# A change to a kernel

A Trainium2 kernel in Tile for eight cores. Each change is traced through the code before it is run; then its result is given, and at the end why.

## The inputs

From the reference program:

~~~python
kernel_name = 'mk_seq_preln_d1_jaxref_r8_2951e1'
_drawn_inputs = setup_float32
def setup_float32(seed: int=0):
    np.random.seed(seed)
    _w = jnp.asarray
    def _L0_attn_setup():
        import jax, jax.numpy as jnp
        import numpy as np
        DIM = 128
        HEADS = 16
        DIM_HEAD = 64
        SCALE = 16.0
        EPS = 1e-05
        def layernorm(x, g):
            mean = jnp.mean(x, axis=-1, keepdims=True)
            var = jnp.var(x, axis=-1, keepdims=True)
            return (x - mean) * jax.lax.rsqrt(var + EPS) * g
        def l2norm(t):
            return t / jnp.maximum(jnp.linalg.norm(t, axis=-1, keepdims=True), 1e-12)
        key = jax.random.key(0)
        ks = jax.random.split(key, 5)
        inner = HEADS * DIM_HEAD
        x = jax.random.normal(ks[0], (2, 256, DIM), dtype=jnp.float32)
        Wq = jax.random.normal(ks[1], (inner, DIM), dtype=jnp.float32) * 0.02
        Wkv = jax.random.normal(ks[2], (2 * DIM_HEAD, DIM), dtype=jnp.float32) * 0.02
        Wout = jax.random.normal(ks[3], (DIM, inner), dtype=jnp.float32) * 0.02
        g1 = jnp.ones((DIM,), dtype=jnp.float32)
        g2 = jnp.ones((DIM,), dtype=jnp.float32)
        return {'x': x, 'g1': g1, 'Wq': Wq, 'Wkv': Wkv, 'Wout': Wout, 'g2': g2}
    _L0_attn_in = _L0_attn_setup()
    def _L0_ffn_setup():
        import jax, jax.numpy as jnp
        import numpy as np
        import math
        N_EXP = 8
        TOP_K = 2
        CAPACITY_FACTOR = 1.25
        def _capacity(num_tokens):
            cap = math.floor(TOP_K * CAPACITY_FACTOR * num_tokens / N_EXP)
            cap += cap % 2
            return int(cap)
        key = jax.random.key(0)
        k1, k2, k3, k4 = jax.random.split(key, 4)
        B, C, d = (4, 128, 128)
        x = jax.random.normal(k1, (B, C, d), dtype=jnp.float32)
        w_g = jax.random.normal(k2, (d, N_EXP), dtype=jnp.float32) * 0.02
        c_fc = jax.random.normal(k3, (N_EXP, d, 4 * d), dtype=jnp.float32) * 0.02
        c_proj = jax.random.normal(k4, (N_EXP, 4 * d, d), dtype=jnp.float32) * 0.02
        return {'x': x, 'w_g': w_g, 'c_fc': c_fc, 'c_proj': c_proj}
    _L0_ffn_in = _L0_ffn_setup()
    _d = {'L0_attn_x': _L0_attn_in['x'], 'L0_attn_g1': _L0_attn_in['g1'], 'L0_attn_Wq': _L0_attn_in['Wq'], 'L0_attn_Wkv': _L0_attn_in['Wkv'], 'L0_attn_Wout': _L0_attn_in['Wout'], 'L0_attn_g2': _L0_attn_in['g2'], 'L0_ffn_w_g': _L0_ffn_in['w_g'], 'L0_ffn_c_fc': _L0_ffn_in['c_fc'], 'L0_ffn_c_proj': _L0_ffn_in['c_proj']}
    _x0 = _d['L0_attn_x']
    _d['L0_attn_x'] = jax.random.normal(jax.random.fold_in(jax.random.key(0), 1), (8, 512, 128), dtype=_x0.dtype)
    del _x0
    return _d
def setup_float32(seed=0):
    import zlib
    import numpy as np
    out = dict(_drawn_inputs(seed))
    spreads = {'L0_attn_g1': (1.0, 0.2), 'L0_attn_g2': (1.0, 0.2)}
    factors = {}
    for name, (base, spread) in spreads.items():
        noise = np.random.default_rng([zlib.crc32(name.encode()), seed]).standard_normal(out[name].shape)
        drawn = base * np.exp(spread * noise) if base else spread * noise
        out[name] = jnp.asarray(drawn.astype(out[name].dtype))
    for name, factor in factors.items():
        out[name] = (out[name] * factor).astype(out[name].dtype)
    return out
def setup_inputs():
    return {k: jnp.asarray(v).astype(jnp.bfloat16) for k, v in setup_float32(0).items()}
~~~

## The kernel

This version passes the check below. Lines that stand in the diff are not repeated here, as marked.

~~~python
import numpy as np
import ml_dtypes
from concourse import mybir
# ... lines 4 to 33 stand in the diff
    pid = nc.sync.partition_id()
# ... lines 35 to 289 stand in the diff
~~~

## The check

Each version is built for the chip and then run in the instruction-level simulator with its race detector on. The run must end, and the outputs must be finite and agree with the reference within bounds. A version can fail by a data race, a semaphore race, a deadlock, NaN or inf, wrong values, a read of memory that it has not written, or a refusal by the build. The simulator fills memory that was never written with NaN and refuses most reads of bytes that still belong to an earlier tile. Tile gives a tile its slot at its first write; tiles of one tag take their slots in the order in which the code first writes them, while other ready work may be reordered; a deadlock over slots is found when the kernel is built. The race detector takes semaphore waits and drains, with what follows from them, as order. Queue order serves between TensorE's matmuls and transposes, except in the row-tile case below; on another engine it does not order a compute instruction's write after an earlier compute instruction's read, whatever the distance. It also counts as data races, when nothing orders them, two engines on one PSUM bank and 32-partition quadrant, reads included; two matmuls from different row tiles of one tiling mode into one bank and quadrant; and two Pool instructions in which different Q7 cores both read or both write the same 16 partitions, the cores being counted from each operand's start partition. A wait on an engine's compute instruction covers its earlier compute instructions. Most reads of SBUF or PSUM bytes last written under another tensor's name are refused, padding included.

## Change 1, to the kernel above

~~~diff
--- before.py
+++ after.py
@@ -4,30 +4,39 @@
 import concourse.bass as bass
 BF = mybir.dt.bfloat16
 F32 = mybir.dt.float32
+I32 = mybir.dt.int32
+U32 = mybir.dt.uint32
 AF = mybir.ActivationFunctionType
 OP = mybir.AluOpType
 AX = mybir.AxisListType
 EPS = 1e-5
 CAP = 1280.0
 G8 = [list(range(8))]
+S32 = float(2.0 ** 32)
+LN2 = float(np.log(2.0))
+ORDER = (3, 2, 1, 0)
 def input_shard_spec():
     return {"L0_attn_x": (("core_a", "core_b", "hbm"), None, None)}
-def _consts():
+def _sel():
+    sel = np.zeros((32, 8, 128))
+    for h in range(16):
+        for k in (h, 16 + h):
+            sel[k, h // 2, (h % 2) * 64:(h % 2) * 64 + 64] = 1
+    return sel.reshape(32, 1024).astype(ml_dtypes.bfloat16)
+def _ctab():
     p = np.arange(128)
     ident = np.eye(128)
     tri = (p[None, :] >= p[:, None]).astype(np.float32)
     ones = np.ones((128, 128))
+    bd = (p[:, None] // 64 == p[None, :] // 64).astype(np.float32)
     bo = (p[:, None] // 64 == np.arange(2)[None, :]).astype(np.float32)
-    sel = np.zeros((128, 8, 128))
-    for h in range(16):
-        sel[h, h // 2, (h % 2) * 64:(h % 2) * 64 + 64] = 1
-        sel[16 + h, h // 2, (h % 2) * 64:(h % 2) * 64 + 64] = 1
-    return np.concatenate([ident, tri, ones, sel.reshape(128, 1024), bo], 1).astype(ml_dtypes.bfloat16)
+    return np.concatenate([ident, tri, ones, bd, bo], 1).astype(ml_dtypes.bfloat16)
 def kernel(tc, ins, outs):
     nc = tc.nc
     x = ins["L0_attn_x"]
     out = outs[0]
-    ctab = nc.inline_tensor(_consts(), name="ctab")
+    ctab = nc.inline_tensor(_ctab(), name="ctab")
+    seltab = nc.inline_tensor(_sel(), name="seltab")
     c = np.arange(8)
     lt = np.repeat((c[None, :] < c[:, None]).astype(np.float32)[:, :, None], 128, 2)
     lttab = nc.inline_tensor(lt, name="lttab")
@@ -35,255 +44,406 @@
     with (
         tc.sbuf_pool(name="cst", bufs=1) as cst,
         tc.sbuf_pool(name="wrk", bufs=2) as wrk,
-        tc.psum_pool(name="ps2", bufs=2) as ps2,
-        tc.psum_pool(name="ps1", bufs=4) as ps1,
+        tc.psum_pool(name="pss", bufs=2) as pss,
+        tc.psum_pool(name="psv", bufs=1) as psv,
+        tc.psum_pool(name="psm", bufs=2) as psm,
+        tc.manual_schedule(),
     ):
-        xs = cst.tile([128, 4, 128], BF, name="xs")
-        nc.sync.dma_start(out=xs[:], in_=x[0].rearrange("(b p) d -> p b d", p=128))
-        C = cst.tile([128, 1410], BF, name="C")
-        nc.scalar.dma_start(out=C[:], in_=ctab[:, :])
-        wq = cst.tile([128, 8, 128], BF, name="wq")
-        nc.sync.dma_start(out=wq[:], in_=ins["L0_attn_Wq"][:, :].rearrange("(c p) d -> p c d", p=128))
-        wkv = cst.tile([128, 128], BF, name="wkv")
-        nc.scalar.dma_start(out=wkv[:], in_=ins["L0_attn_Wkv"][:, :])
-        g1 = cst.tile([128, 1], BF, name="g1")
-        nc.gpsimd.dma_start(out=g1[:], in_=ins["L0_attn_g1"][:].unsqueeze(1))
-        wo = cst.tile([128, 1024], BF, name="wo")
-        nc.gpsimd.dma_start(out=wo[:], in_=ins["L0_attn_Wout"][:, :])
-        g2 = cst.tile([128, 128], BF, name="g2")
-        nc.gpsimd.dma_start(out=g2[:], in_=ins["L0_attn_g2"][:].partition_broadcast(128))
-        wg = cst.tile([128, 8], BF, name="wg")
-        nc.gpsimd.dma_start(out=wg[:], in_=ins["L0_ffn_w_g"][:, :])
-        L0 = cst.tile([8, 128], F32, name="L0")
-        nc.sync.dma_start(out=L0[:], in_=lttab[bass.ds(pid, 1)].rearrange("a c m -> (a c) m"))
-        fc = cst.tile([128, 8, 512], BF, name="fc")
-        nc.sync.dma_start(out=fc[:], in_=ins["L0_ffn_c_fc"][:, :, :].rearrange("e d f -> d e f"))
-        pj = cst.tile([128, 8, 4, 128], BF, name="pj")
-        nc.sync.dma_start(out=pj[:], in_=ins["L0_ffn_c_proj"][:, :, :].rearrange("e (p c) d -> p e c d", c=4))
-        nc.scalar.preload_act_table_set("natural_log_exp_and_others")
-        ident = C[:, 0:128]
-        tri = C[:, 128:256]
-        ones = C[:, 256:384]
-        sel = C[0:32, 384:1408].rearrange("p (a b) -> p a b", a=8)
-        bo = C[:, 1408:1410]
-        ones8 = cst.tile([8, 128], F32, name="ones8")
-        nc.vector.memset(ones8[:], 1.0)
-        g1f = cst.tile([128, 1], F32, name="g1f")
-        nc.vector.tensor_copy(g1f[:], g1[:])
-        def bank(shape, dt, name):
-            return ps1.tile(shape, dt, name=name, tag="b1")
-        wqT = cst.tile([128, 8, 128], BF, name="wqT")
-        woT = cst.tile([128, 8, 128], BF, name="woT")
-        kvT = cst.tile([128, 128], BF, name="kvT")
-        for src, dst in ((lambda i: wq[:, i, :], wqT), (lambda i: wo[:, i * 128:(i + 1) * 128], woT)):
-            t = bank([128, 8, 128], BF, "wt")
-            for i in range(8):
-                nc.tensor.transpose(t[:, i, :], src(i), ident)
-            nc.vector.tensor_copy(dst[:], t[:])
-        t = bank([128, 128], BF, "wt2")
-        nc.tensor.transpose(t[:], wkv[:], ident)
-        nc.vector.tensor_copy(kvT[:], t[:])
-        def ln_stats(src, blks, name, fold):
-            st = wrk.tile([128, blks, 6], F32, name=name + "s")
-            mv = wrk.tile([128, blks, 2], F32, name=name + "m")
-            for b in range(blks):
-                nc.vector.bn_stats(st[:, b, :], src(b))
-                nc.vector.bn_aggr(mv[:, b, :], st[:, b, :])
-            r = wrk.tile([128, blks], F32, name=name + "r")
-            if fold:
-                nc.vector.tensor_scalar(r[:], mv[:, :, 1], 1.0 + EPS, EPS * EPS, OP.mult, OP.add)
-            else:
-                nc.vector.tensor_scalar(r[:], mv[:, :, 1], EPS, None, OP.add)
-            nc.scalar.activation(r[:], r[:], AF.Ln)
-            nc.scalar.activation(r[:], r[:], AF.Exp, scale=-0.5)
-            return mv, r
-        mv, r = ln_stats(lambda b: xs[:, b, :], 4, "l0", True)
-        xn = wrk.tile([128, 4, 128], BF, name="xn")
-        for b in range(4):
-            nc.vector.tensor_scalar(xn[:, b, :], xs[:, b, :], mv[:, b, 0:1], r[:, b:b + 1], OP.subtract, OP.mult)
-        t = bank([128, 4, 128], BF, "xnt")
-        for b in range(4):
-            nc.tensor.transpose(t[:, b, :], xn[:, b, :], ident)
-        xnT = cst.tile([128, 4, 128], BF, name="xnT")
-        nc.vector.tensor_scalar(xnT[:], t[:], g1f[:], None, OP.mult)
-        kp = bank([128, 4, 128], F32, "kp")
-        for b in range(4):
-            nc.tensor.matmul(kp[:, b, :], lhsT=xnT[:, b, :], rhs=kvT[:], start=True, stop=True)
-        va = cst.tile([128, 4, 65], BF, name="va")
-        nc.vector.memset(va[:, :, 64:65], 1.0)
-        nc.vector.tensor_copy(va[:, :, 0:64], kp[:, :, 64:128])
-        ks = wrk.tile([128, 4, 64], F32, name="ks")
-        nc.scalar.activation(ks[:], kp[:, :, 0:64], AF.Square)
-        kss = wrk.tile([128, 4], F32, name="kss")
-        nc.vector.tensor_reduce(kss[:], ks[:], AX.X, OP.add)
-        S32 = float(2.0 ** 32)
-        bq = cst.tile([128, 2], F32, name="bq")
-        nc.vector.memset(bq[:, 0:1], 16.0 * float(np.log(2.0)))
-        nc.vector.memset(bq[:, 1:2], 20.0 * float(np.log(2.0)))
-        def rnorm(dst, src, pre, bcol):
-            nc.vector.tensor_scalar(dst, src, pre, 1e-24, OP.mult, OP.max)
-            nc.scalar.activation(dst, dst, AF.Ln, scale=S32)
-            nc.scalar.activation(dst, dst, AF.Exp, scale=-0.5, bias=bq[:, bcol:bcol + 1])
-        kr = wrk.tile([128, 4], F32, name="kr")
-        rnorm(kr[:], kss[:], 1.0, 0)
-        kn = wrk.tile([128, 4, 2, 64], BF, name="kn")
-        for b in range(4):
-            for u in range(2):
-                nc.vector.tensor_scalar(kn[:, b, u, :], kp[:, b, 0:64], kr[:, b:b + 1], None, OP.mult)
-        t = bank([128, 4, 128], BF, "knt")
-        for b in range(4):
-            nc.tensor.transpose(t[:, b, :], kn[:, b].rearrange("p a d -> p (a d)"), ident)
-        kT = cst.tile([128, 4, 128], BF, name="kT")
-        nc.vector.tensor_copy(kT[:], t[:])
-        x1 = cst.tile([128, 4, 128], F32, name="x1")
-        x2T = cst.tile([128, 4, 128], BF, name="x2T")
-        lg = cst.tile([128, 4, 8], F32, name="lg")
-        for i in (3, 2, 1, 0):
-            qT = wrk.tile([128, 8, 128], BF, name="qT")
-            sq = wrk.tile([128, 8, 128], BF, name="sq")
-            for g in range(2):
-                qp = bank([128, 4, 128], F32, "qp")
-                for u in range(4):
-                    nc.tensor.matmul(qp[:, u, :], lhsT=wqT[:, 4 * g + u, :], rhs=xnT[:, i, :], start=True, stop=True)
-                nc.scalar.activation(sq[:, 4 * g:4 * g + 4, :], qp[:], AF.Square)
-                nc.vector.tensor_copy(qT[:, 4 * g:4 * g + 4, :], qp[:])
-            ss = bank([128, 16], F32, "ss")
-            for u in range(8):
-                nc.tensor.matmul(ss[:, 2 * u:2 * u + 2], lhsT=sq[:, u, :], rhs=bo, start=True, stop=True)
-            rq = wrk.tile([128, 16], F32, name="rq")
-            rnorm(rq[:], ss[:], 256.0, 1)
-            rr = wrk.tile([128, 32], BF, name="rr")
-            nc.vector.tensor_copy(rr[:, 0:16], rq[:])
-            nc.vector.tensor_tensor(rr[:, 16:32], rq[:], rr[:, 0:16], OP.subtract)
-            t = bank([32, 128], BF, "rrt")
-            nc.tensor.transpose(t[:], rr[:], ident)
-            rT = wrk.tile([32, 128], BF, name="rT")
-            nc.vector.tensor_copy(rT[:], t[:])
-            qn = wrk.tile([128, 8, 128], BF, name="qn")
-            for g in range(2):
-                rb = bank([128, 4, 128], F32, "rb")
-                for u in range(4):
-                    nc.tensor.matmul(rb[:, u, :], lhsT=sel[:, 4 * g + u, :], rhs=rT[:], start=True, stop=True)
-                nc.vector.tensor_tensor(qn[:, 4 * g:4 * g + 4, :], qT[:, 4 * g:4 * g + 4, :], rb[:], OP.mult)
-            pT = wrk.tile([128, 4, 2, 2, 4, 128], BF, name="pT")
-            for j in range(i + 1):
-                for g in range(2):
-                    s = ps2.tile([128, 2, 512], F32, name="s", tag="s")
-                    for par in range(2):
-                        lo = 64 * par
-                        nc.tensor.matmul(
-                            s[:, par, :], lhsT=kT[lo:lo + 64, j, :],
-                            rhs=qn[lo:lo + 64, 4 * g:4 * g + 4, :].rearrange("p a t -> p (a t)"),
-                            start=True, stop=True)
-                    nc.scalar.activation(pT[:, j, g].rearrange("p a b t -> p (a b t)"),
-                                         s[:].rearrange("p a n -> p (a n)"), AF.Exp, scale=16.0)
-                    if j == i:
-                        nc.gpsimd.affine_select(
-                            out=pT[:, j, g].rearrange("p a b t -> p (a b) t"),
-                            in_=pT[:, j, g].rearrange("p a b t -> p (a b) t"),
-                            pattern=[[0, 8], [1, 128]], compare_op=OP.is_ge, fill=0.0,
-                            base=0, channel_multiplier=-1)
-            on = wrk.tile([128, 16, 64], BF, name="on")
-            for h0, nh in ((0, 6), (6, 6), (12, 4)):
-                pv = bank([128, 6, 65], F32, "pv")
-                for h in range(h0, h0 + nh):
-                    pr, par = h // 2, h % 2
-                    for j in range(i + 1):
-                        nc.tensor.matmul(pv[:, h - h0, :], lhsT=pT[:, j, pr // 4, par, pr % 4, :],
-                                         rhs=va[:, j, :], start=(j == 0), stop=(j == i))
-                rz = wrk.tile([128, 6, 1], F32, name="rz")
-                nc.vector.reciprocal(rz[:, 0:nh, :], pv[:, 0:nh, 64:65])
-                nc.vector.tensor_tensor(on[:, h0:h0 + nh, :], pv[:, 0:nh, 0:64],
-                                        rz[:, 0:nh, :].to_broadcast([128, nh, 64]), OP.mult)
-            t = bank([128, 8, 128], BF, "ont")
-            onf = on[:].rearrange("p h d -> p (h d)")
-            for u in range(8):
-                nc.tensor.transpose(t[:, u, :], onf[:, u * 128:(u + 1) * 128], ident)
-            oT = wrk.tile([128, 8, 128], BF, name="oT")
-            nc.vector.tensor_copy(oT[:], t[:])
-            ao = bank([128, 128], F32, "ao")
-            for u in range(8):
-                nc.tensor.matmul(ao[:], lhsT=oT[:, u, :], rhs=woT[:, u, :], start=(u == 0), stop=(u == 7))
-            mv, r = ln_stats(lambda b: ao[:], 1, "l1", False)
-            tt = wrk.tile([128, 128], F32, name="tt")
-            nc.vector.scalar_tensor_tensor(tt[:], ao[:], mv[:, 0, 0:1], g2[:], OP.subtract, OP.mult)
-            nc.vector.scalar_tensor_tensor(x1[:, i, :], tt[:], r[:, 0:1], xs[:, i, :], OP.mult, OP.add)
-            mv, r = ln_stats(lambda b: x1[:, i, :], 1, "l2", False)
-            x2 = wrk.tile([128, 128], BF, name="x2")
-            nc.vector.tensor_scalar(x2[:], x1[:, i, :], mv[:, 0, 0:1], r[:, 0:1], OP.subtract, OP.mult)
-            t = bank([128, 128], BF, "x2t")
-            nc.tensor.transpose(t[:], x2[:], ident)
-            nc.vector.tensor_copy(x2T[:, i, :], t[:])
-            t = bank([128, 8], F32, "lgp")
-            nc.tensor.matmul(t[:], lhsT=x2T[:, i, :], rhs=wg[:], start=True, stop=True)
-            nc.vector.tensor_copy(lg[:, i, :], t[:])
-        m8 = cst.tile([128, 4, 8], F32, name="m8")
-        mk = cst.tile([128, 4, 2, 8], BF, name="mk")
-        for b in range(4):
-            nc.vector.max(m8[:, b, :], lg[:, b, :])
-            for k in range(2):
-                nc.vector.tensor_scalar(mk[:, b, k, :], lg[:, b, :], m8[:, b, k:k + 1], None, OP.is_equal)
-        pr2 = cst.tile([128, 4, 2], F32, name="pr2")
-        e2 = wrk.tile([128, 4], F32, name="e2")
-        nc.vector.tensor_tensor(e2[:], m8[:, :, 1], m8[:, :, 0], OP.subtract)
-        nc.scalar.activation(e2[:], e2[:], AF.Exp)
-        den = wrk.tile([128, 4], F32, name="den")
-        nc.vector.tensor_scalar(den[:], e2[:], 1.0, None, OP.add)
-        nc.vector.reciprocal(pr2[:, :, 0], den[:])
-        nc.vector.tensor_tensor(pr2[:, :, 1], e2[:], pr2[:, :, 0], OP.mult)
+        call = cst.tile([8, 16], F32, name="call")
+        every = [cst.tile([128, 8, 128], BF, name=f"every{b}") for b in range(4)]
+        _body(tc, nc, ins, x, out, ctab, seltab, lttab, pid, cst, wrk, pss, psv, psm, call, every)
+def _body(tc, nc, ins, x, out, ctab, seltab, lttab, pid, cst, wrk, pss, psv, psm, call, every):
+    V, S, P, T, Y = nc.vector, nc.scalar, nc.gpsimd, nc.tensor, nc.sync
+    def bank(shape, dt, name):
+        return psm.tile(shape, dt, name=name, tag="m")
+    xs = cst.tile([128, 4, 128], BF, name="xs")
+    xv = x[0].rearrange("(b p) d -> p b d", p=128)
+    Y.dma_start(out=xs[:, 3, :], in_=xv[:, 3, :])
+    wq = cst.tile([128, 8, 128], BF, name="wq")
+    S.dma_start(out=wq[:], in_=ins["L0_attn_Wq"][:, :].rearrange("(p i) d -> p i d", i=8))
+    Y.dma_start(out=xs[:, 0:3, :], in_=xv[:, 0:3, :])
+    C = cst.tile([128, 514], BF, name="C")
+    S.dma_start(out=C[:], in_=ctab[:, :])
+    wkv = cst.tile([128, 128], BF, name="wkv")
+    Y.dma_start(out=wkv[:], in_=ins["L0_attn_Wkv"][:, :])
+    g1 = cst.tile([128, 1], BF, name="g1")
+    S.dma_start(out=g1[:], in_=ins["L0_attn_g1"][:].unsqueeze(1))
+    S.preload_act_table_set("natural_log_exp_and_others")
+    sel_t = cst.tile([32, 8, 128], BF, name="sel")
+    Y.dma_start(out=sel_t[:].rearrange("p a b -> p (a b)"), in_=seltab[:, :])
+    wo = cst.tile([128, 1024], BF, name="wo")
+    Y.dma_start(out=wo[:], in_=ins["L0_attn_Wout"][:, :])
+    g2 = cst.tile([128, 128], BF, name="g2")
+    Y.dma_start(out=g2[:], in_=ins["L0_attn_g2"][:].partition_broadcast(128))
+    wg = cst.tile([128, 8], BF, name="wg")
+    Y.dma_start(out=wg[:], in_=ins["L0_ffn_w_g"][:, :])
+    L0 = cst.tile([8, 128], F32, name="L0")
+    Y.dma_start(out=L0[:], in_=lttab[bass.ds(pid, 1)].rearrange("a c m -> (a c) m"))
+    fc = cst.tile([128, 8, 512], BF, name="fc")
+    Y.dma_start(out=fc[:], in_=ins["L0_ffn_c_fc"][:, :, :].rearrange("e d f -> d e f"))
+    pj = cst.tile([128, 8, 4, 128], BF, name="pj")
+    Y.dma_start(out=pj[:], in_=ins["L0_ffn_c_proj"][:, :, :].rearrange("e (p c) d -> p e c d", c=4))
+    ident = C[:, 0:128]
+    tri = C[:, 128:256]
+    ones = C[:, 256:384]
+    bd = C[:, 384:512]
+    bo = C[:, 512:514]
+    ones8 = cst.tile([8, 128], F32, name="ones8")
+    V.memset(ones8[:], 1.0)
+    bq = cst.tile([128, 3], F32, name="bq")
+    V.memset(bq[:, 0:1], 16.0 * LN2)
+    V.memset(bq[:, 1:2], 20.0 * LN2)
+    V.memset(bq[:, 2:3], float(2.0 ** -63))
+    va = cst.tile([128, 4, 65], BF, name="va")
+    V.memset(va[:, :, 64:65], 1.0)
+    io8 = cst.tile([128, 8], F32, name="io8")
+    P.iota(io8[:], pattern=[[1, 8]], base=0, channel_multiplier=0, allow_small_or_imprecise_dtypes=True)
+    st = cst.tile([128, 4, 6], F32, name="st")
+    mv = cst.tile([128, 4, 2], F32, name="mv")
+    rs = cst.tile([128, 4], F32, name="rs")
+    xn = cst.tile([128, 4, 128], BF, name="xn")
+    xnT = cst.tile([128, 4, 128], BF, name="xnT")
+    wqT = cst.tile([128, 8, 128], BF, name="wqT")
+    kvT = cst.tile([128, 128], BF, name="kvT")
+    woT = cst.tile([128, 8, 128], BF, name="woT")
+    def lnstat(b0, b1):
+        for b in range(b0, b1):
+            V.bn_stats(st[:, b, :], xs[:, b, :])
+        for b in range(b0, b1):
+            V.bn_aggr(mv[:, b, :], st[:, b, :])
+        r = rs[:, b0:b1]
+        V.tensor_scalar(r, mv[:, b0:b1, 1], 1.0 + EPS, EPS * EPS, OP.mult, OP.add)
+        S.activation(r, r, AF.Ln)
+        S.activation(r, r, AF.Exp, scale=-0.5)
+    def center(b):
+        V.tensor_scalar(xn[:, b, :], xs[:, b, :], mv[:, b, 0:1], rs[:, b:b + 1], OP.subtract, OP.mult)
+    lnstat(3, 4)
+    g1f = cst.tile([128, 1], F32, name="g1f")
+    V.tensor_copy(g1f[:], g1[:])
+    t = bank([128, 8, 128], BF, "wqt")
+    for i in range(8):
+        T.transpose(t[:, i, :], wq[:, i, :], ident)
+    tk = bank([128, 128], BF, "wkt")
+    T.transpose(tk[:], wkv[:], ident)
+    V.tensor_scalar(wqT[:].rearrange("d u (r i e) -> d (u r) i e", r=2, i=8),
+                    t[:].rearrange("d i (h e) -> d h i e", h=16), g1f[:], None, OP.mult)
+    center(3)
+    t = bank([128, 128], BF, "xt3")
+    T.transpose(t[:], xn[:, 3, :], ident)
+    V.tensor_copy(xnT[:, 3, :], t[:])
+    V.tensor_scalar(kvT[:, 0:64].rearrange("d (i e) -> d i e", i=8),
+                    tk[:, 0:64].rearrange("d (e i) -> d i e", i=8), g1f[:], None, OP.mult)
+    V.tensor_scalar(kvT[:, 64:128], tk[:, 64:128], g1f[:], None, OP.mult)
+    qn = [cst.tile([128, 8, 128], BF, name=f"qn{i}") for i in range(4)]
+    qps = pss.tile([128, 2, 512], F32, name="q3", tag="s")
+    sbs = pss.tile([128, 2, 512], F32, name="b3", tag="s")
+    sq3 = wrk.tile([128, 2, 512], BF, name="sq3")
+    r3 = cst.tile([128, 2, 512], F32, name="r3")
+    for g in range(2):
+        for u in range(4):
+            T.matmul(qps[:, g, u * 128:(u + 1) * 128], lhsT=wqT[:, 4 * g + u, :], rhs=xnT[:, 3, :], start=True, stop=True)
+    for g in range(2):
+        S.activation(sq3[:, g, :], qps[:, g, :], AF.Square)
+        T.matmul(sbs[:, g, :], lhsT=bd, rhs=sq3[:, g, :], start=True, stop=True)
+    lnstat(0, 3)
+    for b in range(3):
+        center(b)
+    t = bank([128, 3, 128], BF, "xt")
+    for b in range(3):
+        T.transpose(t[:, b, :], xn[:, b, :], ident)
+    V.tensor_copy(xnT[:, 0:3, :], t[:])
+    kp = bank([128, 4, 128], F32, "kp")
+    for b in range(4):
+        T.matmul(kp[:, b, :], lhsT=xnT[:, b, :], rhs=kvT[:], start=True, stop=True)
+    ks = cst.tile([128, 4, 64], F32, name="ks")
+    kr = cst.tile([128, 4, 1], F32, name="kr")
+    for g in range(2):
+        S.activation(r3[:, g, :], sbs[:, g, :], AF.Ln, scale=256.0 * S32, bias=bq[:, 2:3])
+        S.activation(r3[:, g, :], r3[:, g, :], AF.Exp, scale=-0.5, bias=bq[:, 1:2])
+        if g == 0:
+            S.activation(ks[:], kp[:, :, 0:64], AF.Square)
+            V.tensor_reduce(kr[:, :, 0], ks[:], AX.X, OP.add)
+            V.tensor_scalar(kr[:, :, 0], kr[:, :, 0], 1e-24, None, OP.max)
+            S.activation(kr[:, :, 0], kr[:, :, 0], AF.Ln, scale=S32)
+            S.activation(kr[:, :, 0], kr[:, :, 0], AF.Exp, scale=-0.5, bias=bq[:, 0:1])
+    kn = cst.tile([128, 4, 2, 64], BF, name="kn")
+    V.scalar_tensor_tensor(qn[3][:, 0:4, :].rearrange("p a t -> p (a t)"), r3[:, 0, :], 16e12, qps[:, 0, :], OP.min, OP.mult)
+    V.tensor_tensor(kn[:], kp[:, :, 0:64].unsqueeze(2).to_broadcast([128, 4, 2, 64]),
+                    kr[:].unsqueeze(2).to_broadcast([128, 4, 2, 64]), OP.mult)
+    tkn = bank([128, 4, 128], BF, "tkn")
+    kT = cst.tile([128, 4, 128], BF, name="kT")
+    for b in (3, 2, 1, 0):
+        T.transpose(tkn[:, b, :], kn[:, b].rearrange("p a d -> p (a d)"), ident)
+    V.tensor_copy(kT[:], tkn[:])
+    V.scalar_tensor_tensor(qn[3][:, 4:8, :].rearrange("p a t -> p (a t)"), r3[:, 1, :], 16e12, qps[:, 1, :], OP.min, OP.mult)
+    V.tensor_copy(va[:, :, 0:64], kp[:, :, 64:128])
+    x1 = cst.tile([128, 4, 128], F32, name="x1")
+    x2T = cst.tile([128, 4, 128], BF, name="x2T")
+    m8 = cst.tile([128, 4, 8], F32, name="m8")
+    mk = cst.tile([128, 4, 2, 8], BF, name="mk")
+    pT = {}
+    on = {}
+    def wout_prep():
+        t = bank([128, 8, 128], BF, "wot")
+        for i in range(8):
+            T.transpose(t[:, i, :], wo[:, i * 128:(i + 1) * 128], ident)
+        V.tensor_copy(woT[:], t[:])
+        yield
+    def qprep(i):
+        qT = wrk.tile([128, 8, 128], BF, name="qT")
+        sq = wrk.tile([128, 8, 128], BF, name="sq")
+        for g in range(2):
+            qp = bank([128, 4, 128], F32, "qp")
+            for u in range(4):
+                T.matmul(qp[:, u, :], lhsT=wqT[:, 4 * g + u, :], rhs=xnT[:, i, :], start=True, stop=True)
+            a = slice(4 * g, 4 * g + 4)
+            V.tensor_copy(qT[:, a, :], qp[:])
+            P.tensor_tensor(sq[:, a, :], qT[:, a, :], qT[:, a, :], OP.mult)
+            yield
+        yield
+        ss = bank([128, 16], F32, "ss")
+        for u in range(8):
+            T.matmul(ss[:, 2 * u:2 * u + 2], lhsT=sq[:, u, :], rhs=bo, start=True, stop=True)
+        rq = wrk.tile([128, 16], F32, name="rq")
+        V.tensor_scalar(rq[:], ss[:], 256.0, 1e-24, OP.mult, OP.max)
+        S.activation(rq[:], rq[:], AF.Ln, scale=S32)
+        S.activation(rq[:], rq[:], AF.Exp, scale=-0.5, bias=bq[:, 1:2])
+        rr = wrk.tile([128, 32], BF, name="rr")
+        yield
+        V.tensor_copy(rr[:, 0:16], rq[:])
+        V.tensor_tensor(rr[:, 16:32], rq[:], rr[:, 0:16], OP.subtract)
+        yield
+        t = bank([32, 128], BF, "rrt")
+        T.transpose(t[:], rr[:], ident)
+        rT = wrk.tile([32, 128], BF, name="rT")
+        V.tensor_copy(rT[:], t[:])
+        yield
+        for g in range(2):
+            rb = bank([128, 4, 128], F32, "rb")
+            for u in range(4):
+                T.matmul(rb[:, u, :], lhsT=sel_t[:, 4 * g + u, :], rhs=rT[:], start=True, stop=True)
+            V.tensor_tensor(qn[i][:, 4 * g:4 * g + 4, :], qT[:, 4 * g:4 * g + 4, :], rb[:], OP.mult)
+            yield
+    def pvgroup(i, g):
+        pv = psv.tile([128, 2, 512], F32, name="pv", tag="v")
+        js = list(range(i - 1, -1, -1)) + [i]
+        for hh in range(8):
+            u, par = hh // 2, hh % 2
+            o = pv[:, hh // 4, (hh % 4) * 65:(hh % 4) * 65 + 65]
+            for n, j in enumerate(js):
+                T.matmul(o, lhsT=pT[i, g, j][:, par, u, :], rhs=va[:, j, :], start=(n == 0), stop=(n == i))
+            if hh % 4 == 3 and hh < 7:
+                yield
+        pvv = pv[:, :, 0:260].rearrange("p a (h c) -> p a h c", c=65)
+        rz = wrk.tile([128, 2, 4, 1], F32, name="rz")
+        V.reciprocal(rz[:], pvv[:, :, :, 64:65])
+        V.tensor_tensor(on[i][:, 8 * g:8 * g + 8, :].rearrange("p (a h) d -> p a h d", a=2),
+                        pvv[:, :, :, 0:64], rz[:].to_broadcast([128, 2, 4, 64]), OP.mult)
+        yield
+    def rstd(name, var, newton):
+        v = wrk.tile([128, 1], F32, name=name)
+        V.tensor_scalar(v[:], var, EPS, None, OP.add)
+        r = wrk.tile([128, 1], F32, name=name + "r")
+        if not newton:
+            S.activation(r[:], v[:], AF.Ln)
+            S.activation(r[:], r[:], AF.Exp, scale=-0.5)
+            return r
+        V.tensor_scalar(r[:].bitcast(I32), v[:].bitcast(I32), 1, None, OP.logical_shift_right)
+        V.tensor_scalar(r[:].bitcast(I32), r[:].bitcast(I32), -1.0, float(0x5f3759df), OP.mult, OP.add)
+        a = wrk.tile([128, 1], F32, name=name + "a")
+        for _ in range(3):
+            V.scalar_tensor_tensor(a[:], r[:], r[:], v[:], OP.mult, OP.mult)
+            V.tensor_scalar(a[:], a[:], -0.5, 1.5, OP.mult, OP.add)
+            V.tensor_tensor(r[:], r[:], a[:], OP.mult)
+        return r
+    def tail(i, newton):
+        t = bank([128, 8, 128], BF, "ont")
+        onf = on[i][:].rearrange("p h d -> p (h d)")
+        for u in range(8):
+            T.transpose(t[:, u, :], onf[:, u * 128:(u + 1) * 128], ident)
+        oT = wrk.tile([128, 8, 128], BF, name="oT")
+        V.tensor_copy(oT[:], t[:])
+        yield
+        ao = bank([128, 128], F32, "ao")
+        for u in range(8):
+            T.matmul(ao[:], lhsT=oT[:, u, :], rhs=woT[:, u, :], start=(u == 0), stop=(u == 7))
+        s6 = wrk.tile([128, 6], F32, name="s6")
+        m2 = wrk.tile([128, 2], F32, name="m2")
+        V.bn_stats(s6[:], ao[:])
+        V.bn_aggr(m2[:], s6[:])
+        tt = wrk.tile([128, 128], F32, name="tt")
+        V.scalar_tensor_tensor(tt[:], ao[:], m2[:, 0:1], g2[:], OP.subtract, OP.mult)
+        r = rstd("va1", m2[:, 1:2], newton)
+        yield
+        V.scalar_tensor_tensor(x1[:, i, :], tt[:], r[:, 0:1], xs[:, i, :], OP.mult, OP.add)
+        s6 = wrk.tile([128, 6], F32, name="s6")
+        m2 = wrk.tile([128, 2], F32, name="m2")
+        V.bn_stats(s6[:], x1[:, i, :])
+        V.bn_aggr(m2[:], s6[:])
+        r = rstd("va2", m2[:, 1:2], newton)
+        yield
+        x2 = wrk.tile([128, 128], BF, name="x2")
+        V.tensor_scalar(x2[:], x1[:, i, :], m2[:, 0:1], r[:, 0:1], OP.subtract, OP.mult)
+        yield
+        t = bank([128, 128], BF, "x2t")
+        T.transpose(t[:], x2[:], ident)
+        V.tensor_copy(x2T[:, i, :], t[:])
+        yield
+        t = bank([128, 8], F32, "lgp")
+        T.matmul(t[:], lhsT=x2T[:, i, :], rhs=wg[:], start=True, stop=True)
+        lg = wrk.tile([128, 8], F32, name="lg")
+        V.tensor_copy(lg[:], t[:])
+        ix = wrk.tile([128, 8], U32, name="ix")
+        V.max_with_indices(m8[:, i, :], ix[:], lg[:])
+        ixf = wrk.tile([128, 2, 1], F32, name="ixf")
+        V.tensor_copy(ixf[:, :, 0], ix[:, 0:2])
+        V.tensor_tensor(mk[:, i], io8[:].unsqueeze(1).to_broadcast([128, 2, 8]),
+                        ixf[:].to_broadcast([128, 2, 8]), OP.is_equal)
+        yield
+    wt = cst.tile([128, 4, 8], F32, name="wt")
+    def routing():
         rk = bank([128, 5, 16], F32, "rk")
-        for b in range(5):
+        for b in (4, 0, 1, 2, 3):
             last = min(b, 3)
             for bb in range(last + 1):
-                nc.tensor.matmul(rk[:, b, :], lhsT=tri if bb == b else ones,
-                                 rhs=mk[:, bb].rearrange("p k e -> p (k e)"), start=(bb == 0), stop=(bb == last))
+                T.matmul(rk[:, b, :], lhsT=tri if bb == b else ones,
+                         rhs=mk[:, bb].rearrange("p k e -> p (k e)"), start=(bb == 0), stop=(bb == last))
         cnt = cst.tile([1, 16], F32, name="cnt")
-        nc.vector.tensor_copy(cnt[:], rk[0:1, 4, :])
+        V.tensor_copy(cnt[:], rk[0:1, 4, :])
         rks = cst.tile([128, 4, 16], F32, name="rks")
-        nc.vector.tensor_copy(rks[:], rk[:, 0:4, :])
-        call = cst.tile([8, 16], F32, name="call")
+        V.tensor_copy(rks[:], rk[:, 0:4, :])
         with tc.collective(replica_groups=G8, shared_outs=[call[:]], sems=1) as cc:
             (recv,) = cc.sems
             inc = cc.remote_dma_broadcast_einops(call[:], cnt[:], remote_sem=recv, repeat="R p f -> S (R p) f")
             cc.wait_inc(recv, inc, acquire=[call[:]])
+        pr2 = cst.tile([128, 4, 2], F32, name="pr2")
+        dv = wrk.tile([128, 4], F32, name="dv")
+        V.tensor_tensor(dv[:], m8[:, :, 0], m8[:, :, 1], OP.subtract)
+        S.activation(dv[:], dv[:], AF.Tanh, scale=0.5)
+        V.tensor_scalar(pr2[:, :, 0], dv[:], 0.5, 0.5, OP.mult, OP.add)
+        V.tensor_scalar(pr2[:, :, 1], dv[:], -0.5, 0.5, OP.mult, OP.add)
+        yield
+        yield
         bs = bank([128, 16], F32, "bs")
-        nc.tensor.matmul(bs[:], lhsT=L0[:], rhs=call[:], start=True, stop=False)
-        nc.tensor.matmul(bs[:, 8:16], lhsT=ones8[:], rhs=call[:, 0:8], start=False, stop=True)
+        T.matmul(bs[:], lhsT=L0[:], rhs=call[:], start=True, stop=False)
+        T.matmul(bs[:, 8:16], lhsT=ones8[:], rhs=call[:, 0:8], start=False, stop=True)
         thr = wrk.tile([128, 1, 16], F32, name="thr")
-        nc.vector.tensor_scalar(thr[:, 0, :], bs[:], -1.0, CAP, OP.mult, OP.add)
+        V.tensor_scalar(thr[:, 0, :], bs[:], -1.0, CAP, OP.mult, OP.add)
         kpm = wrk.tile([128, 4, 16], F32, name="kpm")
-        nc.vector.tensor_tensor(kpm[:], rks[:], thr[:].to_broadcast([128, 4, 16]), OP.is_le)
-        nc.vector.tensor_tensor(kpm[:], kpm[:], mk[:].rearrange("p b k e -> p b (k e)"), OP.mult)
-        wt = cst.tile([128, 4, 8], F32, name="wt")
+        V.tensor_tensor(kpm[:], rks[:], thr[:].to_broadcast([128, 4, 16]), OP.is_le)
+        V.tensor_tensor(kpm[:], kpm[:], mk[:].rearrange("p b k e -> p b (k e)"), OP.mult)
         w1 = wrk.tile([128, 4, 2, 8], F32, name="w1")
-        nc.vector.tensor_tensor(w1[:], kpm[:].rearrange("p b (k e) -> p b k e", k=2),
-                                pr2[:].unsqueeze(3).to_broadcast([128, 4, 2, 8]), OP.mult)
-        nc.vector.tensor_tensor(wt[:], w1[:, :, 0, :], w1[:, :, 1, :], OP.add)
-        ob = cst.tile([128, 4, 128], BF, name="ob")
-        x2f = x2T[:].rearrange("p b t -> p (b t)")
-        fcv = fc[:].rearrange("d e (f c) -> d e c f", c=4)
-        for e in range(8):
-            hT = wrk.tile([128, 4, 512], BF, name="hT")
-            for g in range(2):
-                s = ps2.tile([128, 2, 512], F32, name="h", tag="s")
-                for u in range(2):
-                    nc.tensor.matmul(s[:, u, :], lhsT=fcv[:, e, 2 * g + u, :], rhs=x2f, start=True, stop=True)
-                nc.scalar.activation(hT[:, 2 * g:2 * g + 2, :], s[:], AF.Gelu)
-            y = bank([128, 4, 128], F32, "y")
-            for b in range(4):
-                for u in range(4):
-                    nc.tensor.matmul(y[:, b, :], lhsT=hT[:, u, b * 128:(b + 1) * 128], rhs=pj[:, e, u, :],
-                                     start=(u == 0), stop=(u == 3))
-            for b in range(4):
-                dst = ob if e == 7 else x1
-                nc.vector.scalar_tensor_tensor(dst[:, b, :], y[:, b, :], wt[:, b, e:e + 1], x1[:, b, :], OP.mult, OP.add)
-        every = cst.tile([128, 8, 512], BF, name="every")
-        with tc.collective(replica_groups=G8, shared_outs=[every[:]], sems=1) as cc:
+        V.tensor_tensor(w1[:], kpm[:].rearrange("p b (k e) -> p b k e", k=2),
+                        pr2[:].unsqueeze(3).to_broadcast([128, 4, 2, 8]), OP.mult)
+        V.tensor_tensor(wt[:], w1[:, :, 0, :], w1[:, :, 1, :], OP.add)
+        yield
+    units = []
+    for i in ORDER:
+        on[i] = cst.tile([128, 16, 64], BF, name=f"on{i}")
+        for g in range(2):
+            for j in [i] + list(range(i - 1, -1, -1)):
+                units.append((i, g, j))
+    tasks = []
+    def step(n=1):
+        for _ in range(n):
+            for task in list(tasks):
+                try:
+                    next(task)
+                except StopIteration:
+                    tasks.remove(task)
+    def scores(un):
+        i, g, j = un
+        s = pss.tile([128, 2, 512], F32, name="s", tag="s")
+        for par in range(2):
+            lo = 64 * par
+            T.matmul(s[:, par, :], lhsT=kT[lo:lo + 64, j, :],
+                     rhs=qn[i][lo:lo + 64, 4 * g:4 * g + 4, :].rearrange("p a t -> p (a t)"), start=True, stop=True)
+        return s
+    def chain(*gens):
+        for gg in gens:
+            yield from gg
+    sp = scores(units[0])
+    tasks.append(chain(wout_prep(), qprep(2)))
+    for n, (i, g, j) in enumerate(units):
+        s = sp
+        if n + 1 < len(units):
+            sp = scores(units[n + 1])
+        pt = cst.tile([128, 2, 4, 128], BF, name=f"pT{i}{g}{j}")
+        pT[i, g, j] = pt
+        S.activation(pt[:].rearrange("p a b t -> p (a b t)"), s[:].rearrange("p a n -> p (a n)"), AF.Exp, scale=16.0)
+        if j == i:
+            v = pt[:].rearrange("p a b t -> p (a b) t")
+            P.affine_select(out=v, in_=v, pattern=[[0, 8], [1, 128]], compare_op=OP.is_ge, fill=0.0,
+                            base=0, channel_multiplier=-1)
+        step()
+        if j == 0 or i == 0:
+            if g == 0:
+                tasks.append(pvgroup(i, 0))
+            else:
+                tasks.append(chain(pvgroup(i, 1), tail(i, i < 2)))
+                if i >= 2:
+                    tasks.append(qprep(i - 2))
+    fcv = fc[:].rearrange("d e (f c) -> d e c f", c=4)
+    hT = {}
+    def hidden(b, ep):
+        s = pss.tile([128, 2, 512], F32, name="h", tag="s")
+        for k in range(2):
+            for u in range(4):
+                T.matmul(s[:, k, u * 128:(u + 1) * 128], lhsT=fcv[:, 2 * ep + k, u, :], rhs=x2T[:, b, :], start=True, stop=True)
+        return s
+    def gelu(b, ep, s):
+        h = cst.tile([128, 2, 4, 128], BF, name=f"hT{b}{ep}")
+        hT[b, ep] = h
+        S.activation(h[:].rearrange("p a c t -> p (a c t)"), s[:].rearrange("p a n -> p (a n)"), AF.Gelu)
+    ob = cst.tile([128, 4, 128], BF, name="ob")
+    def combine(b, ep):
+        h = hT[b, ep]
+        y = bank([128, 2, 128], F32, "y")
+        for k in range(2):
+            for u in range(4):
+                T.matmul(y[:, k, :], lhsT=h[:, k, u, :], rhs=pj[:, 2 * ep + k, u, :], start=(u == 0), stop=(u == 3))
+        for k in range(2):
+            e = 2 * ep + k
+            dst = ob if e == 7 else x1
+            V.scalar_tensor_tensor(dst[:, b, :], y[:, k, :], wt[:, b, e:e + 1], x1[:, b, :], OP.mult, OP.add)
+    def store(b):
+        with tc.collective(replica_groups=G8, shared_outs=[every[b][:]], sems=1) as cc:
             (recv,) = cc.sems
-            obf = ob[:].rearrange("p b d -> p (b d)")
-            inc = cc.remote_dma_broadcast_einops(every[:], obf, remote_sem=recv, repeat="R p f -> S p R f")
-            cc.wait_inc(recv, inc, acquire=[every[:]])
-        for r in range(8):
-            eng = nc.sync if r % 2 else nc.scalar
-            eng.dma_start(out=out[r].rearrange("(b p) d -> p b d", p=128),
-                          in_=every[:, r, :].rearrange("p (b d) -> p b d", b=4))
+            inc = cc.remote_dma_broadcast_einops(every[b][:], ob[:, b, :], remote_sem=recv, repeat="R p f -> S p R f")
+            cc.wait_inc(recv, inc, acquire=[every[b][:]])
+        for h in range(2):
+            Y.dma_start(out=out[4 * h:4 * h + 4, b * 128:(b + 1) * 128, :].rearrange("r p d -> p r d"),
+                        in_=every[b][:, 4 * h:4 * h + 4, :])
+    fun = [(b, ep) for b in ORDER for ep in range(4)]
+    done = [0]
+    def advance(limit):
+        while done[0] < limit:
+            b, ep = fun[done[0]]
+            combine(b, ep)
+            done[0] += 1
+            if ep == 3:
+                store(b)
+            return
+    tail0 = tasks
+    hp = hidden(*fun[0])
+    routed = False
+    for n, (b, ep) in enumerate(fun):
+        s = hp
+        gelu(b, ep, s)
+        step()
+        if n + 1 < len(fun):
+            if fun[n + 1][0] < 2:
+                while tasks:
+                    step()
+            hp = hidden(*fun[n + 1])
+        if not tasks:
+            if not routed:
+                tasks.append(routing())
+                routed = True
+            else:
+                for _ in range(2):
+                    advance(n)
+    while tasks:
+        step()
+    while done[0] < 16:
+        advance(16)
~~~

### Trace

1. Hunks in order.
 - Header: adds `I32`, `U32`, `S32`, `LN2`, `ORDER`. `_consts` splits into `_sel` (32 x 1024) and `_ctab` (128 x 514, with a new block diagonal `bd`).
 - Pools: `pss` bufs 2, `psv` bufs 1, `psm` bufs 2, plus `tc.manual_schedule()`. `call` and `every0..3` are allocated first.
 - Prologue: loads move to the SP and ACT queues, and `Wq` is read as `(p i) d`. Block 3 gets its own query path through `qps`, `sbs`, `r3`, `qn[3]`. Keys go through `kn`, `tkn`, `kT`.
 - Generators: `wout_prep`, `qprep`, `pvgroup` and `tail` are advanced by `step()` between score units, `routing` in the expert loop. `pT`, `qn`, `on` become single-buffered tiles.
 - Experts: `hidden`, `gelu`, `combine` work per block and expert pair. `store` runs one collective per block.

2. PSUM space. `s`, `q3`, `b3`, `h` are [128, 2, 512] fp32, which is 4 KiB or two banks; two buffers make four banks. `pv` takes two banks with one buffer. `psm` takes two. The sum is 8 of 8 banks. SBUF growth is modest: twenty `pT` tiles of 2 KiB are 40 KiB, sixteen `hT` tiles 32 KiB, `fc` and `pj` 16 KiB, and the `every`, `qn`, `on` tiles 8 KiB per group of four. That is far below about 208 KiB.

3. Prologue slots in tag `m`. `wqt` and `wkt` take both slots. `xt3` is next and needs `wqt`, whose reader (`wqT`) is written earlier in the code. `xt` follows `xt3`, read by the `xnT[:, 3, :]` copy before it. `kp` follows `wkt`, read already by both `kvT` writes. `tkn` follows `xt`, read by the copy to `xnT[:, 0:3, :]`. No cycle arises here.

4. Prologue slots in tag `s`. `q3` and `b3` hold both. The first `scores(units[0])` needs `b3`, last read by the `Ln` activations, placed earlier. `scores(units[1])` needs `q3`, whose last reader is the second `scalar_tensor_tensor` into `qn[3][:, 4:8, :]`. Closed by those lines. `qn[3]` is fully written before `sp = scores(units[0])`.

5. Weight permutation. With `(p i)`, transpose i holds in column p the row 8p+i. Head h owns p = 8h..8h+7, so `"d i (h e) -> d h i e"` puts it at (i, e) inside the head's 64. `kvT` for keys maps row 8e+i to position (i, e) as well. Both sides permute alike, so the dot product over 64 is unchanged, and sums of squares are too. Values keep their order. This closes.

6. `psv` with one buffer: can a later `pvgroup` write before an earlier one has been read? Near the end, `pvgroup(1,1)` starts at n=18 and ends at n=19. `pvgroup(0,0)` sits later in `tasks`, so its first half at n=19 comes after the `reciprocal` and multiply of its predecessor. `pvgroup(0,1)` is likewise behind `pvgroup(0,0)`. List order closes it.

7. `psm` across yields: each generator's bank (`wot`, `qp`, `ss`, `rrt`, `rb`, `ont`, `ao`, `x2t`, `lgp`, `rk`, `bs`) has its last reader before the next `yield`. For `ao` that is `tt`, written before `rstd`. No bank is held over an interleave.

8. Now the writers of `qn[2]`, `qn[1]`, `qn[0]`. The only one is the last loop of `qprep`: `V.tensor_tensor(qn[i][:, 4 * g:4 * g + 4, :], ...)`. Does it always stand before `scores`, which has `rhs=qn[i][lo:lo + 64, 4 * g:4 * g + 4, :]`? Each `step()` gives one `next` per task, so the steps can be counted.
 - `chain(wout_prep(), qprep(2))`: next 1 does the Wout transposes. Next 2 is `qp` g=0. Next 3 is `qp` g=1. Next 4 reaches only the bare `yield`. Next 5 does `ss`, `rq`. Next 6 does `rr`. Next 7 does `rT`. Next 8 writes `qn[2][:, 0:4]`. Next 9 writes `qn[2][:, 4:8]`.

9. Units: for i=3, two groups of four j make indices 0..7. Index 8 is (2, 0, 2). In trip n the order is `sp = scores(units[n + 1])`, then the `Exp`, then `step()`.
 - Trip n=0: `scores(units[1])`, then next 1.
 - Trip n=3: `scores(units[4])`, then next 4, which issues nothing.
 - Trip n=6: `scores(units[7])`, then next 7 (`rT`).
 - Trip n=7: `scores(units[8])` is called with seven nexts done. It reads `qn[2][0:64, 0:4, :]` and `qn[2][64:128, 0:4, :]`. Next 8, which writes these bytes, comes only after it in the same trip.
 So the matmul is emitted before the first write of `qn[2]`.

10. Could an earlier call write it or advance the task more? `step(n=1)` is always called without an argument in this loop, and no `step()` precedes n=0. No memset touches `qn`, and the prologue writes `qn[3]` only. Each `qn[i]` is its own named tile in `cst`. The count stands.

11. Could the scheduler put the write first? The write is later in program order, so dependency tracking makes it wait for the matmul's read, not the reverse. A reordering would break that write-after-read dependency. `tc.manual_schedule()` gives no line that would turn it round.

12. The other blocks. `qprep(1)` is appended at the end of trip 7. Units of i=2 are 8..13, and `scores(units[14])` for (1, 0, 1) is called at n=13 after five nexts (n=8..12). `qprep` alone needs seven for its g=0 write. `qprep(0)` is appended at n=13, and `scores(units[18])` for (0, 0, 0) comes at n=17 after three nexts. Both read unwritten tiles too, so the miss is systematic rather than a single off-by-one.

13. Remaining places. `x2T` for b=2: `tail(2)` starts after n=13, and its chain's seventh next (`x2t`) is the first step of the expert loop, while `hidden(2, 0)` comes after the fourth step there. For b<2, `while tasks: step()` drains the tails first. Routing: `wt` is written in the third next, and `advance` runs only once `tasks` is empty again. In `store`, `wait_inc(..., acquire=...)` precedes the output DMAs. Nothing earlier than step 9 fails on the lines seen.

14. Weighing. The certain fault, on every schedule that respects the code's order, is the read of `qn[2]` by `scores(units[8])` before its only writer. The matmul takes bytes no instruction has written, so the stop should come as a read of unwritten memory before any NaN is carried to an output. A refusal or slot deadlock at build time, because the tile has no slot at its read, is the lesser possibility. The forecast is a failure by an unwritten read.

Verdict before the run: it reads memory that it has not written, or goes out of bounds (chance of passing: 4 in 100).

### Result

The version read memory that it had not written, or went out of bounds.

~~~text
concourse.bass_interp.WorkerFailure: Worker process crashed during simulation: 1 (exit code 1), 2 (exit code 1), 3 (exit code 1), 4 (exit code 1), 5 (exit code 1), 6 (exit code 1), 7 (exit code 1), 8 (exit code 1)
Worker 1 raised RuntimeError: Attempt to read data for sbuf tensor qn2_189 (id: 38) accessed memory that's uninitialized
(The other workers' errors are in this exception's `raised`, and on stderr.)
~~~

## Trying a fix

Steps 8 and 9 found this fault: `qn2_189` in Worker 1's message is `qn[2]`, read by `scores(units[8])`. Step 12 adds `qn[1]` and `qn[0]`. The repair must finish each `qprep` before the first `scores` of its block; that call site covers all three.

~~~diff
--- before.py
+++ after.py
@@ -368,4 +368,7 @@
         s = sp
         if n + 1 < len(units):
+            if units[n + 1][0] != i:
+                while tasks:
+                    step()
             sp = scores(units[n + 1])
         pt = cst.tile([128, 2, 4, 128], BF, name=f"pT{i}{g}{j}")
~~~

At trips 7, 13 and 17 all pending tasks end before the next block's `scores`, so both halves of each `qn[i]` are written. The `pT` tiles that the drained `pvgroup` tasks read are of earlier trips, and `tail` reads what `pvgroup` wrote; no new tile appears, and PSUM stays at 8 banks. The banks taken have their readers before each yield. The hidden risk is in the later half, never reached before: the Newton root, the routing and the four `store` collectives with their semaphore counts. It should pass. Chance of passing: 75 in 100.

The patched version passed the check.

The run confirms that the patch cures the fault, in the simulator and not on a chip. It over-orders: `while tasks` also drains `pvgroup` and `tail`, which gives up part of their interleaving with score units. "must finish each `qprep`" is too strong, since a block's first `scores` reads only `0:4`. "have their readers before each yield" is false for `pv`, held over a yield; list order protects it. The guard covers all three blocks; no run tested one alone.

## Why change 1 failed

The deciding rule is the stated check's: a plain matmul's read of memory that nothing has written is refused. The other half is dependency tracking, by which a read waits for writes that stand before it in the code and for none that stand after it. Before the change each block computed its own `qn` inside the block's trip, above its score matmuls, so no count of `next` calls mattered.

A chip would be harmed too, by the code: the scores would be formed from bytes that hold no queries.

The trace in hindsight. The forecast was right. Steps 8 to 10 decided it, and the recount agrees with them and with step 12: five calls against seven for `qn[1]`, three against seven for `qn[0]`.

The build did not stop the version first, the lesser possibility kept open in step 14. The further misses of step 12 were not seen in a run of their own; the patched version closes them with the same lines. The patched version's pass also fits step 13: the lines after the score loop, the routing and the stores needed no repair. It does not test that step's count for `x2T` of block 2, because the drain at trip 17 now ends `tail(2)` before the expert loop.

To carry over. Where generators are advanced between trips of a loop, count the `next` calls each needs up to its write and the calls made before the first read, with the prefetch of the next unit and any task chained in front included.
